# A change to a kernel

A Trainium2 kernel in raw Bass. Each change is traced through the code before it is run; then its result is given, and at the end why.

## The inputs

From the reference program:

~~~python
kernel_name = 'mk_xattn_ffn_d1_seqx_r4_41db5a'
~~~

The reference program's inputs, by name, type and shape:

~~~text
x: float32 [8, 256, 256]
ctx_1024: float32 [8, 120, 256]
mask_SxS2_bk1: bool [256, 120]
mask_BxS2_bf0: bool [8, 120]
L0_xattn_Wq: float32 [256, 256]
L0_xattn_bq: float32 [256]
L0_xattn_Wk: float32 [256, 256]
L0_xattn_bk: float32 [256]
L0_xattn_Wv: float32 [256, 256]
L0_xattn_bv: float32 [256]
L0_xattn_Wo: float32 [256, 256]
L0_xattn_bo: float32 [256]
L0_ffn_router_w: float32 [256, 8]
L0_ffn_router_b: float32 [8]
L0_ffn_expert_w: float32 [8, 256, 256]
L0_ffn_expert_b: float32 [8, 256]
~~~

## The kernel

This version passes the check below. Parts that the changes do not touch are left out, as marked.

~~~python
from contextlib import ExitStack
import concourse.bass as bass
from concourse import mybir
F32 = mybir.dt.float32
F32R = mybir.dt.float32r
BF16 = mybir.dt.bfloat16
U8 = mybir.dt.uint8
U32 = mybir.dt.uint32
I32 = mybir.dt.int32
ALU = mybir.AluOpType
ACT = mybir.ActivationFunctionType
AX_X = mybir.AxisListType.X
P = 128
BIG = float(2 ** 100)
EPS = 1e-5
def xattn_moe_kernel(nc, x, ctx_in, masks_in, pads_in, Wq, Wk, Wv, Wo, bq_bk, bv, bo,
                     router_w, router_b, expert_w, expert_b, out):
    B, T, D = x.shape
    S = 120
    Q = 30
    E = router_w.shape[1]
    H = 16
    DK = D // H
    SCALE = 1.0 / float(DK) ** 0.5
    KC = D // P
    TH = T // P
    G = 4
    NQ = H // G
    NP = TH * 2
    NF = 8
    NT = B * TH
    NJ = S // Q
    FB = (0, 5, B)
    NSP = [(FB[p + 1] - FB[p]) * TH for p in range(2)]
    NBP = [n + E - 1 for n in NSP]
    NB = sum(NBP)
    HR = 20
    CW = D + 4
    C_GATE, C_ID, C_MEAN, C_DEV = D, D + 1, D + 2, D + 3
    NS = max(NSP)
    CAPR = P + NS * P
    U0 = CAPR // P
    es = ExitStack()
    bias_d = nc.dram_tensor("expert_bias_parts", [2, E, D], F32).ap()
    rows_d = [nc.dram_tensor(f"rows_by_expert_{p}", [E * CAPR, CW], F32).ap() for p in range(2)]
    out_rows = out.rearrange("b t d -> (b t) d")
    with es:
        def sb(name, shape, dt=F32):
            return es.enter_context(nc.sbuf_tensor(name, shape, dt))
        def sem(name):
            return es.enter_context(nc.semaphore(name))
# ... lines 52 to 141 left out
        ps = [es.enter_context(nc.psum_tensor(f"ps{i}", [P, 512], F32)) for i in range(4)]
        two = [es.enter_context(nc.psum_tensor(f"two{i}", [P, 2, 512], F32)) for i in range(2)]
        TR, PJ, OV = ps[0], ps[1], ps[3]
        SC = [two[r // 2][:, r % 2, :] for r in range(4)]
        RT = ps[2]
# ... lines 147 to 150 left out
        def tile_row(r):
            return slice(32 * r, 32 * r + 32)
        def keys_of(ap):
            return ap.rearrange("p (j q) -> p j q", j=NJ)[:, :, 0:Q]
        NCONST = 19
        NLATE = 12
        S_ = {}
        def s(name):
            if name not in S_:
                S_[name] = sem(name)
            return S_[name]
        for n in ("d_w0 d_w1 d_w2 d_w3 d_e d_bqk d_mk d_kp d_bv d_bias d_z0 d_z1 d_c0 d_c1 d_sc0 d_sc1 d_ebs d_ebp "
                  "c_pool c_nm c_late c_ebp c_warm c_dve c_va v_bv a_T a_mk a_kbH a_kbL "
                  "g_r1 g_r2 p_xT p_q p_k p_v p_st p_pv p_mx p_T p_ot p_on p_op p_hT p_lg "
                  "v_kp a_xT a_qH a_kH a_exp a_oT a_hT a_hn a_le "
                  "v_ve1 v_xn v_qL v_kL v_va v_mx v_on v_x1 v_ve2 v_nb v_lc v_oh "
                  "a_ov v_bo p_rk v_slot v_be a_eb v_eb p_bT a_bT a_ob p_by v_by "
                  "dve").split() + [f"d_x{b}" for b in range(B)] + [f"d_hb{i}" for i in range(HR)] + [f"d_o{i}" for i in range(HR)]:
            s(n)
        block = es.enter_context(nc.Block())
        ITER = range(-1, B)
        def phase(b):
            return int(b >= FB[1])
        def phase_of_block(j):
            return int(j >= NBP[0])
        def place_in_cum(t):
            return t + phase(t // TH)
        def hidden_bank(b):
            return PJk if B - 3 <= b < B - 1 else TRk
        TURN = [SC[0][:, 0:D], SC[1][:, 0:D]]
        PROD = [SC[2][:, 0:D], SC[3][:, 0:D], OV[:, 0:D]]
        def tiles(b):
            return slice(TH * b, TH * b + TH)
        @block.sync
        def _(sp):
            def load(b):
                sp.dma_start(xr[:, tiles(b), 0:D], x[b].rearrange("(h p) d -> p h d", p=P)).then_inc(s(f"d_x{b}"), 16)
            load(0)
            sp.dma_start(ctxs[:, 0, :, :], ctx_in[:, 0, :, :]).then_inc(s("d_c0"), 16)
            sp.dma_start(bqk[:, :, :], bq_bk).then_inc(s("d_bqk"), 16)
            sp.dma_start(am8[:, :], masks_in).then_inc(s("d_mk"), 16)
            load(1)
            sp.wait_ge(s("c_pool"), 1)
            for r in range(NP):
                sp.dma_start(kp8[32 * r + Q:32 * r + Q + 1, :, :], pads_in).then_inc(s("d_kp"), 16)
            sp.dma_start(bv_b[:, :], bv.partition_broadcast(P)).then_inc(s("d_bv"), 16)
            sp.dma_start(rb_b[:, :], router_b.partition_broadcast(P)).then_inc(s("d_bias"), 16)
            sp.dma_start(eb[:, :], expert_b).then_inc(s("d_bias"), 16)
            sp.dma_start(r_nat[:, :, :], router_w.rearrange("(k p) e -> p k e", p=P)).then_inc(s("d_bias"), 16)
            sp.dma_start(bo_b[:, :], bo.partition_broadcast(P)).then_inc(s("d_bias"), 16)
            sp.wait_ge(s("d_w2"), 16)
            for b in range(2, B):
                load(b)
            for k in range(KC):
                sp.dma_start(ew[:, k, :, :], expert_w.rearrange("e (k p) d -> k p e d", p=P)[k]).then_inc(s("d_e"), 16)
            sp.wait_ge(s("c_dve"), 2)
            zeros = zer[:, :].unsqueeze(1).to_broadcast([P, E, CW])
            sp.dma_start(rows_d[0].rearrange("(e r) d -> r e d", e=E)[0:P], zeros).then_inc(s("d_z0"), 16)
            sp.wait_ge(s("a_eb"), 1)
            sp.wait_ge(s("v_eb"), 1)
            sp.dma_start(bias_d.rearrange("n e d -> e n d"), ebs[:, :, :].bitcast(F32)).then_inc(s("d_ebs"), 16)
            sp.wait_ge(s("d_ebs"), 16)
            sp.wait_ge(s("c_ebp"), 2 + E // 2)
            for n in range(2):
                sp.dma_start(ebp[n:n + 1, :, :].bitcast(F32), bias_d[n:n + 1]).then_inc(s("d_ebp"), 16)
            sp.dma_start(rows_d[1].rearrange("(e r) d -> r e d", e=E)[0:P], zeros).then_inc(s("d_z1"), 16)
            rows = {}
            def load_addresses(p, n):
                some = range(n, min(n + 4, NBP[p]))
                _, values = nc.values_load_multi_w_load_instructions(
                    ra[0:1, p, some.start:some.stop], (mybir.EngineType.SP,), min_val=0, max_val=E * CAPR - P,
                    skip_runtime_bounds_check_because="a block starts at most CAPR - P rows into its expert's range")
                rows.update(zip(some, values))
            def load_block(j):
                p = phase_of_block(j)
                n = j - NBP[0] * p
                if n % 4 == 0 and n:
                    load_addresses(p, n)
                if j >= HR:
                    sp.wait_ge(s(f"d_o{j % HR}"), 16 * (j // HR))
                sp.dma_start(hb[:, j % HR, :], rows_d[p][bass.ds(rows[n], P), :]).then_inc(s(f"d_hb{j % HR}"), 16)
            for p in range(2):
                sp.wait_ge(s("v_be"), 2 * p + 1)
                load_addresses(p, 0)
                sp.wait_ge(s(f"d_z{p}"), 16)
                sp.wait_ge(s(f"d_sc{p}"), 16 * NSP[p])
                for j in range(NBP[p]):
                    load_block(NBP[0] * p + j)
            for i in range(HR):
                sp.wait_ge(s(f"d_o{i}"), 16 * len([j for j in range(NB) if j % HR == i]))
        @block.gpsimd
        def _(pool):
# ... lines 243 to 267 left out
            for e in range(2):
                pool.tensor_copy(keys_of(msel[:, e, :]),
                                 idq[:, e:e + 1].unsqueeze(2).to_broadcast([P, NJ, Q])).then_inc(c, 1)
            def late_constants():
                n = s("c_late")
                pool.iota(iota8[:, :], pattern=[[1, E]], base=0, channel_multiplier=0,
                          allow_small_or_imprecise_dtypes=True).then_inc(n, 1)
                pool.memset(utri[:, :], 1.0).then_inc(n, 1)
                pool.memset(tri8[:, :, :], 1.0).then_inc(n, 1)
                pool.memset(onesb[:, :], 1.0).then_inc(n, 1)
                pool.iota(j128[:, :, :], pattern=[[CAPR, E], [P, NS]], base=P, channel_multiplier=0,
                          allow_small_or_imprecise_dtypes=True).then_inc(n, 1)
                pool.iota(jrow[:, :], pattern=[[P, NBP[0]]], base=0, channel_multiplier=0,
                          allow_small_or_imprecise_dtypes=True).then_inc(n, 1)
                pool.iota(jblk[:, :], pattern=[[1, NBP[0]]], base=0, channel_multiplier=0,
                          allow_small_or_imprecise_dtypes=True).then_inc(n, 1)
                for p in range(2):
                    pool.iota(cum[:, TH * FB[p] + p, :], pattern=[[U0, E]], base=1, channel_multiplier=0,
                              allow_small_or_imprecise_dtypes=True).then_inc(n, 1)
                pool.iota(xr[:, :, C_ID].bitcast(I32), pattern=[[P, NT]], base=0, channel_multiplier=1).then_inc(n, 1)
                pool.wait_ge(n, NLATE - 2)
                pool.affine_select(out=utri[:, :], in_=utri[:, :], compare_op=ALU.is_gt, fill=0.0,
                                   base=0, pattern=[[1, P]], channel_multiplier=-1).then_inc(n, 1)
                pool.affine_select(out=tri8[:, :, :], in_=tri8[:, :, :], compare_op=ALU.is_ge, fill=0.0,
                                   base=0, pattern=[[1, E], [-1, E]], channel_multiplier=0).then_inc(n, 1)
            def bias_operands():
                n = s("c_ebp")
                pool.memset(oner[:, :].bitcast(F32), 0.0).then_inc(n, 1)
                for e in range(0, E, 2):
                    pool.memset(ebp[:, e:e + 2, :].bitcast(F32), 0.0).then_inc(n, 1)
                pool.wait_ge(n, 1)
                pool.memset(oner[0:2, :].bitcast(F32), 1.0).then_inc(n, 1)
            def rsqrt1(b):
                pool.wait_ge(s("v_ve1"), b + 1)
                if b >= 1:
                    pool.wait_ge(s("v_xn"), b)
                pool.tensor_tensor(rs1[:, :], ve1[:, :], mhalf[:, :], ALU.pow).then_inc(s("g_r1"), 1)
            def rsqrt2(b):
                pool.wait_ge(s("v_ve2"), b + 1)
                pool.tensor_tensor(rs2[:, tiles(b)], ve2[:, :], mhalf[:, :], ALU.pow).then_inc(s("g_r2"), 1)
            def scatter(b):
                p = phase(b)
                if b == FB[p]:
                    pool.wait_ge(s(f"d_z{p}"), 16)
                    pool.wait_ge(s("c_late"), NLATE)
                pool.wait_ge(s("v_slot"), b + 1)
                for t in range(TH * b, TH * b + TH):
                    pool.indirect_dma_start(rows_d[p], bass.IndirectOffsetOnAxis(ap=slot[:, t:t + 1], axis=0),
                                            xr[:, t, :], None).then_inc(s(f"d_sc{p}"), 16)
            def store_block(j):
                pool.wait_ge(s("v_by"), j + 1)
                pool.indirect_dma_start(out_rows, bass.IndirectOffsetOnAxis(
                    ap=hb[:, j % HR, C_ID:C_ID + 1].bitcast(U32), axis=0), ob[:, j % HR, :], None,
                    bounds_check=B * T - 1, oob_is_err=False).then_inc(s(f"d_o{j % HR}"), 16)
            rsqrt1(0)
            pool.memset(nm[:, :, :, :, :], 0.0).then_inc(s("c_nm"), 1)
            rsqrt1(1)
            for i in ITER:
                A, C = i + 2, i - 1
                if i == -1:
                    late_constants()
                if A + 1 < B:
                    rsqrt1(A + 1)
                if 0 <= i - 3:
                    if i < B - 1:
                        pool.wait_ge(s("p_st"), 2 * NP * (i + 1))
                    scatter(i - 3)
                if i == 1:
                    bias_operands()
                if 0 <= C < B:
                    rsqrt2(C)
            scatter(B - 3)
            store_block(0)
            rsqrt2(B - 1)
            for j in range(1, 4):
                store_block(j)
            scatter(B - 2)
            store_block(4)
            scatter(B - 1)
            for j in range(5, NB):
                store_block(j)
        RT_LG = RT[:, 256:256 + TH * E].rearrange("p (h e) -> p h e", h=TH)
        RT_RK = RT[:, 272:272 + TH * E].rearrange("p (h e) -> p h e", h=TH)
        RT_TOT = RT[:, 288:288 + E]
        RTb = RT[:, 0:KC * T // 2].bitcast(BF16).rearrange("p (c t) -> p c t", c=KC)
        @block.tensor
        def _(pe):
            def three(out_ap, l, r):
                n = 0
                for k in range(KC):
                    for a, c in ((l[0], r[0]), (l[0], r[1]), (l[1], r[0])):
                        n += 1
                        t = pe.matmul(out_ap, a(k), c(k), start=(n == 1), stop=(n == 3 * KC))
                return t
            def turn4(bank, src):
                for k in range(KC):
                    for h in range(TH):
                        t = pe.transpose(bank[:, k, h * P:(h + 1) * P], src(h, k), identf[:, :])
                return t
            def full(out_ap, l, r):
                for k in range(KC):
                    t = pe.matmul(out_ap, l(k), r(k), start=(k == 0), stop=(k == KC - 1))
                return t
            def a_keys(b):
                if b == 0:
                    pe.wait_ge(s("d_w1"), 16)
                pe.wait_ge(s("d_c1") if b else s("d_c0"), 16)
                for m in range(KC):
                    t = full(TR[:, m * S:(m + 1) * S], lambda k: w_nat[:, 1, k, m * P:(m + 1) * P],
                             lambda k: keys_of(ctxs[:, b, k, :]))
                t.then_inc(s("p_k"), 1)
            def a_values(b):
                if b == 0:
                    pe.wait_ge(s("d_w2"), 16)
                read("v_kL", b)
                full(TR[:, 0:D], lambda k: ctxs[:, b, k, :], lambda k: w_nat[:, 2, k, :]).then_inc(s("p_v"), 1)
            def a_x_turn(b):
                pe.wait_ge(s("v_xn"), b + 1)
                turn4(PJk, lambda h, k: xn[:, h, k * P:(k + 1) * P]).then_inc(s("p_xT"), 1)
            def a_queries(b):
                pe.wait_ge(s("a_xT"), b + 1)
                if b == 0:
                    pe.wait_ge(s("d_w0"), 16)
                for m in range(KC):
                    t = full(PJk[:, m, :], lambda k: w_nat[:, 0, k, m * P:(m + 1) * P], lambda k: xT[:, k, :])
                t.then_inc(s("p_q"), 1)
            def mx(b, h):
                if h == 0:
                    if b == 0:
                        pe.wait_ge(s("a_mk"), 3)
                    pe.wait_ge(s("v_kp"), 1 if b < 2 else 2)
                for g in range(NP // 2):
                    pair = (2 * g, 2 * g + 1)
                    if b >= 1:
                        pe.wait_ge(s("a_exp"), NP * (b - 1) + NP // 2 * h + g + 1)
                    elif h == 1:
                        pe.wait_ge(s("v_mx"), g + 1)
                    for j in range(NJ):
                        for r in pair:
                            pe.matmul(SC[r][:, 0:G * S].rearrange("p (g s) -> p g s", g=G)[:, :, j * Q:(j + 1) * Q],
                                      am[tile_row(r), j, h * P:(h + 1) * P],
                                      idb[tile_row(r), b, j * Q:(j + 1) * Q].unsqueeze(1).to_broadcast([32, G, Q]),
                                      start=(j == 0), stop=False)
                    if h == 0 and g == 0:
                        pe.wait_ge(s("a_kbH"), b + 1)
                        pe.wait_ge(s("a_qH"), KC * (b + 1))
                    for c in range(KC):
                        for r in pair:
                            t = pe.matmul(SC[r][:, c * 2 * S:(c + 1) * 2 * S], qH[tile_row(r), b % 3, c, h * P:(h + 1) * P],
# ... lines 417 to 458 left out
            def c_out_turn(b):
                pe.wait_ge(s("a_ov"), 2 * b + 2)
                for h, bank in ((1, PJ), (0, TR)):
                    if h == 0:
                        read("v_va", b + 3)
                    else:
                        read("v_x1", b - 1)
                        read("v_qL", b + 2)
                    for g in range(H // G):
                        t = pe.transpose(bank[:, g * P:(g + 1) * P], ou[:, g, h * P:(h + 1) * P], identf[:, :])
                    t.then_inc(s("p_ot"), 1)
            def c_norm_turn(b):
                pe.wait_ge(s("v_on"), TH * (b + 1))
                turn4(TRk, lambda h, k: on[:, h, k * P:(k + 1) * P]).then_inc(s("p_on"), 1)
            def c_project(b):
                pe.wait_ge(s("a_oT"), b + 1)
                if b == 0:
                    pe.wait_ge(s("d_w3"), 16)
                for h in range(TH):
                    for k in range(KC):
                        t = pe.matmul(PJk[:, h, :], oT[:, k, h * P:(h + 1) * P], w_nat[:, 3, k, :],
                                      start=(k == 0), stop=(k == KC - 1))
                t.then_inc(s("p_op"), 1)
            def c_hidden_turn(b):
                pe.wait_ge(s("a_hn"), b + 1)
                turn4(hidden_bank(b), lambda h, k: xr[:, TH * b + h, k * P:(k + 1) * P]).then_inc(s("p_hT"), 1)
            def c_logits(b):
                pe.wait_ge(s("a_hT"), b + 1)
                if b == 0:
                    pe.wait_ge(s("d_bias"), 16 * 4)
                if b >= 1:
                    pe.wait_ge(s("v_lc"), b)
                    pe.wait_ge(s("v_slot"), b)
                if b == FB[1]:
                    pe.wait_ge(s("v_be"), 2)
                for h in range(TH):
                    t = full(RT_LG[:, h, :], lambda k: hT[:, k, h * P:(h + 1) * P], lambda k: r_nat[:, k, :])
                t.then_inc(s("p_lg"), 1)
            def r_ranks(b):
                pe.wait_ge(s("v_oh"), b + 1)
                if b == 0:
                    pe.wait_ge(s("c_late"), NLATE)
                if b >= 1:
                    pe.wait_ge(s("v_slot"), b)
                for h in range(TH):
                    t = TH * b + h
                    pe.matmul(RT_RK[:, h, :], utri[:, :], oh[:, t, :], start=True, stop=False)
                    m = pe.matmul(RT_RK[:, h, :], onesb[:, :], cum[:, place_in_cum(t), :], start=False, stop=True)
                if b + 1 in FB:
                    m = pe.matmul(RT_TOT, onesb[:, :], cum[:, place_in_cum(t) + 1, :], start=True, stop=True)
                m.then_inc(s("p_rk"), 1)
            experts = {}
            def block_step(j):
                if j < NB:
                    p = phase_of_block(j)
                    n = j - NBP[0] * p
                    if n == 0:
                        pe.wait_ge(s("v_be"), 2 * p + 2)
                    if n % 4 == 0:
                        some = range(n, min(n + 4, NBP[p]))
                        _, values = nc.values_load_multi_w_load_instructions(
                            be[0:1, p, some.start:some.stop], (mybir.EngineType.PE,), min_val=0, max_val=E - 1,
                            skip_runtime_bounds_check_because="DVE takes the minimum with E - 1")
                        experts.update((NBP[0] * p + a, v) for a, v in zip(some, values))
                    pe.wait_ge(s(f"d_hb{j % HR}"), 16 * (j // HR + 1))
                    if j == 0:
                        pe.wait_ge(s("v_mx"), NP * B)
                        pe.wait_ge(s("a_exp"), NP * B)
                    if j >= 2:
                        pe.wait_ge(s("a_bT"), j - 1)
                    for k in range(KC):
                        t = pe.transpose(TURN[j % 2][:, k * P:(k + 1) * P],
                                         hb[:, j % HR, k * P:(k + 1) * P], identf[:, :])
                    t.then_inc(s("p_bT"), 1)
                if j >= 2:
                    m = j - 2
                    e = experts.pop(m)
                    pe.wait_ge(s("a_bT"), m + 1)
                    if m == 0:
                        pe.wait_ge(s("d_ebp"), 32)
                        pe.wait_ge(s("c_ebp"), 2 + E // 2)
                        pe.wait_ge(s("d_e"), 16 * KC)
                    if m >= 3:
                        pe.wait_ge(s("v_by"), m - 2)
                    prod = PROD[m % 3].rearrange("p (o d) -> p o d", o=1)
                    pe.matmul(prod, oner[:, :], ebp[:, bass.ds(e, 1), :], start=True, stop=False)
                    for k in range(KC):
                        t = pe.matmul(prod, bT[:, m % 3, k, :], ew[:, k, bass.ds(e, 1), :], start=False, stop=(k == KC - 1))
                    t.then_inc(s("p_by"), 1)
            def read(name, b, per=1):
                if 0 <= b < B:
                    pe.wait_ge(s(name), per * (b + 1))
# ... lines 551 to 553 left out
            pe.wait_ge(s("c_warm"), 1)
            keep_warm(9)
            a_keys(0)
            keep_warm(4)
            pe.wait_ge(s("c_pool"), NCONST)
            a_x_turn(0)
            keep_warm(3)
            a_queries(0)
            a_values(0)
            for i in ITER:
                A, M, C, R = i + 2, i + 1, i - 1, i - 2
                isA, isM, isS, isC, isR = (0 <= n < B for n in (A, M, i, C, R))
                for f in range(NF):
                    if f == 0:
                        if isS:
                            st(i, 0)
                        if i == -1:
                            mx(M, 0)
                            read("v_va", M)
                            a_keys(A)
                    if f == 1:
                        if isA and i >= 0:
                            a_values(A)
                        if isC:
                            c_out_turn(C)
                    if f == 2:
                        if isM and i >= 0:
                            mx(M, 0)
                    if f == 3:
                        if isS:
                            pv(i, 0)
                            pv(i, 1)
                        if isR:
                            pe.wait_ge(s("v_on"), TH * C + 2)
                            c_hidden_turn(R)
                        if i == B - 1:
                            c_norm_turn(C)
                        if isA:
                            if isC:
                                pe.wait_ge(s("v_on"), TH * C + 1)
                            read("v_qL", M)
                            a_x_turn(A)
                    if f == 4:
                        if isS:
                            st(i, 1)
                        if i == -1:
                            mx(M, 1)
                            a_values(A)
                    if f == 5:
                        if isC:
                            if isR:
                                pe.wait_ge(s("a_hT"), R + 1)
                            if i < B - 1:
                                c_norm_turn(C)
                            else:
                                c_project(C)
                        if isR and i < B - 1:
                            c_logits(R)
                        if isA:
                            a_queries(A)
                    if f == 6:
                        if isM and i >= 0:
                            mx(M, 1)
                    if f == 7:
                        if isS:
                            pv(i, 2)
                            pv(i, 3)
                        if isC and i < B - 1:
                            read("v_qL", A)
                            c_project(C)
                        if i == B - 1:
                            c_logits(R)
                        if i == 0:
                            read("v_va", A)
                            a_keys(A + 1)
                            keep_warm(4, RT)
                        if isM:
                            read("v_slot", R - 1)
                            turn_max(M)
                        if A + 1 < B and i:
                            read("v_va", A)
                            a_keys(A + 1)
                        if isR and i < B - 1:
                            if isM:
                                pe.wait_ge(s("a_T"), M + 1)
                            r_ranks(R)
            c_out_turn(B - 1)
            block_step(0)
            block_step(1)
            c_norm_turn(B - 1)
            c_hidden_turn(B - 2)
            r_ranks(B - 3)
            block_step(2)
            pe.wait_ge(s("a_hT"), B - 1)
            c_project(B - 1)
            block_step(3)
            c_logits(B - 2)
            block_step(4)
            block_step(5)
            r_ranks(B - 2)
            c_hidden_turn(B - 1)
            block_step(6)
            c_logits(B - 1)
            block_step(7)
            block_step(8)
            r_ranks(B - 1)
            for j in range(9, NB + 2):
                block_step(j)
        @block.scalar
        def _(act):
            def block_copy(m):
                act.wait_ge(s("p_bT"), m + 1)
                if m >= 3:
                    act.wait_ge(s("p_by"), m - 2)
                act.activation(bT[:, m % 3, :, :], TURN[m % 2], ACT.Copy).then_inc(s("a_bT"), 1)
            def block_residual(m):
                if m >= HR:
                    act.wait_ge(s(f"d_o{m % HR}"), 16 * (m // HR))
                row = hb[:, m % HR, :]
                act.activation(ob[:, m % HR, :], row[:, 0:D], ACT.Identity, scale=row[:, C_DEV:C_DEV + 1],
                               bias=row[:, C_MEAN:C_MEAN + 1]).then_inc(s("a_ob"), 1)
            def block_step(j):
                if j < NB:
                    block_copy(j)
                if j >= 1:
                    block_residual(j - 1)
            def exp(b, e):
                for g in range(NP // 2):
                    act.wait_ge(s("p_st"), 2 * NP * b + NP * e + 2 * g + 2)
                    if b or e:
                        act.wait_ge(s("p_pv"), NQ * b + 2 * e - 1 + g)
                    act.activation(pr[:, 2 * g:2 * g + 2, :, :], two[g][:, :, :], ACT.Exp, scale=SCALE,
                                   bias=kpf[:, b:b + 1]).then_inc(s("a_exp"), 1)
            def out_copy(b, half):
                act.wait_ge(s("p_pv"), 4 * b + 2 * half + 2)
                if b >= 1:
                    act.wait_ge(s("p_ot"), TH * b)
                act.activation(ou[:, 2 * half:2 * half + 2, :], OVg, ACT.Copy).then_inc(s("a_ov"), 1)
            def keys_high(b):
                act.wait_ge(s("p_k"), b + 1)
                if b >= 1:
                    act.wait_ge(s("v_kL"), b)
                    act.wait_ge(s("a_kbH"), b)
                for m in range(KC):
                    act.activation(kH[:, m, :], TR[:, m * S:(m + 1) * S], ACT.Identity,
                                   bias=bqk[:, 1, m:m + 1]).then_inc(s("a_kH"), 1)
            def x_high(b):
                act.wait_ge(s("p_xT"), b + 1)
                if b >= 1:
                    act.wait_ge(s("p_q"), b)
                act.activation(xT[:, :, :], PJ[:, :], ACT.Copy).then_inc(s("a_xT"), 1)
            def queries_high(b):
                act.wait_ge(s("p_q"), b + 1)
                for m in range(KC):
                    act.activation(qH[:, b % 3, m, :], PJk[:, m, :], ACT.Identity,
                                   bias=bqk[:, 0, m:m + 1]).then_inc(s("a_qH"), 1)
            def gate_exp(b):
                act.wait_ge(s("v_lc"), b + 1)
                act.activation(le[:, :, :], lc[:, :, :], ACT.Exp).then_inc(s("a_le"), 1)
            def norm_high(b):
                act.wait_ge(s("p_on"), b + 1)
                if b >= 1:
                    act.wait_ge(s("p_op"), b)
                act.activation(oT[:, :, :], TR[:, :], ACT.Copy).then_inc(s("a_oT"), 1)
            def hidden_high(b):
                act.wait_ge(s("p_hT"), b + 1)
                if b >= 1:
                    act.wait_ge(s("p_lg"), b)
                act.activation(hT[:, :, :], hidden_bank(b), ACT.Copy).then_inc(s("a_hT"), 1)
            def max_copy(b):
                act.wait_ge(s("p_T"), b + 1)
                act.activation(tX[:, b % 2, :, :], RTb, ACT.Copy).then_inc(s("a_T"), 1)
            def hidden(b):
                act.wait_ge(s("v_nb"), b + 1)
                for h in range(TH):
                    t = TH * b + h
                    a = act.activation(xr[:, t, 0:D], xr[:, t, 0:D], ACT.Identity, scale=rs2[:, t:t + 1],
                                       bias=nb2[:, t:t + 1])
                a.then_inc(s("a_hn"), 1)
# ... lines 733 to 745 left out
                    act.wait_ge(s("c_dve"), 4)
                for e in range(2):
                    a = act.activation(kbH[:, b % 3, :, e, :].rearrange("p k (j q) -> p k j q", j=NJ)[:, :, :, 0:Q],
                                       kH[:, :, :].rearrange("p k (j q) -> p k j q", j=NJ).bitcast(F32), ACT.Copy,
                                       scale=ind[:, e:e + 1])
                a.then_inc(s("a_kbH"), 1)
            def keys_masked_low(b):
                act.wait_ge(s("v_kL"), b + 1)
                for e in range(2):
                    a = act.activation(kbL[:, b % 3, :, e, :].rearrange("p k (j q) -> p k j q", j=NJ)[:, :, :, 0:Q],
                                       kL[:, b % 2, :, :].rearrange("p k (j q) -> p k j q", j=NJ), ACT.Copy,
                                       scale=ind[:, e:e + 1])
                a.then_inc(s("a_kbL"), 1)
            def split_expert_bias():
                act.wait_ge(s("d_bias"), 16 * 4)
                act.activation(ebs[:, 0, :], eb[:, :], ACT.Copy).then_inc(s("a_eb"), 1)
            act.dma_start(w_nat[:, 1, :, :], Wk).then_inc(s("d_w1"), 16)
            act.dma_start(w_nat[:, 0, :, :], Wq).then_inc(s("d_w0"), 16)
            act.wait_ge(s("c_warm"), 1)
            act.activation(lc[:, 0, 0:1], warm[:, 0:1], ACT.Exp)
            act.wait_ge(s("d_c0"), 16)
            act.dma_start(w_nat[:, 2, :, :], Wv).then_inc(s("d_w2"), 16)
            act.dma_start(ctxs[:, 1:B, :, :], ctx_in[:, 1:B, :, :]).then_inc(s("d_c1"), 16)
            act.dma_start(w_nat[:, 3, :, :], Wo).then_inc(s("d_w3"), 16)
            act.wait_ge(s("d_bqk"), 16)
            keys_high(0)
            x_high(0)
            masks()
            keys_masked_high(0)
            queries_high(0)
            keys_masked_low(0)
            for i in ITER:
                A, M, C, R = i + 2, i + 1, i - 1, i - 2
                isA, isM, isS, isC, isR = (0 <= n < B for n in (A, M, i, C, R))
                for f in range(NF):
                    if f == 0:
                        if i == -1:
                            keys_high(A)
                        if isS:
                            exp(i, 0)
                    if f == 1:
                        if isR:
                            hidden(R)
                    if f == 2:
                        if isA and i >= 0:
                            keys_masked_high(A)
                    if f == 3:
                        if isS:
                            out_copy(i, 0)
                        if isR:
                            hidden_high(R)
                        if i == B - 1:
                            norm_high(C)
                        if isA:
                            x_high(A)
                        if i == -1:
                            keys_masked_high(A)
                    if f == 4:
                        if isS:
                            exp(i, 1)
                    if f == 5:
                        if isR and i < B - 1:
                            gate_exp(R)
                        if isC and i < B - 1:
                            norm_high(C)
                        if isA:
                            queries_high(A)
                    if f == 7:
                        if isS:
                            out_copy(i, 1)
                        if i == B - 1:
                            gate_exp(R)
                        if i == -1:
                            max_copy(M)
                        if isA:
                            keys_masked_low(A)
                        if isM and i >= 0:
                            max_copy(M)
                        if A + 1 < B:
                            keys_high(A + 1)
                        if i == 0:
                            split_expert_bias()
            block_step(0)
            block_step(1)
            hidden(B - 2)
            norm_high(B - 1)
            hidden_high(B - 2)
            block_step(2)
            block_step(3)
            block_step(4)
            hidden(B - 1)
            gate_exp(B - 2)
            block_step(5)
            hidden_high(B - 1)
            block_step(6)
            block_step(7)
            gate_exp(B - 1)
            for j in range(8, NB + 1):
                block_step(j)
        @block.vector
        def _(v):
            cnt = [0]
            def link(ins):
                cnt[0] += 1
                ins.then_inc(s("dve"), 1)
                v.wait_ge(s("dve"), cnt[0])
            v.memset(warm[:, :], 1.0).then_inc(s("c_warm"), 1)
            v.memset(zer[:, :], 0.0).then_inc(s("c_dve"), 1)
            v.wait_ge(s("c_dve"), 1)
            v.memset(zer[:, C_ID:C_ID + 1].bitcast(U32), 2 * B * T).then_inc(s("c_dve"), 1)
            v.memset(done[:, :, 0:1], 1.0).then_inc(s("c_dve"), 1)
            def ln_stats(b, stt, mvt, vet, name):
                for h in range(TH):
                    i = v.bn_stats(stt[:, h, :], xr[:, TH * b + h, 0:D])
                link(i)
                for h in range(TH):
                    i = v.bn_aggr(mvt[:, h, :], stt[:, h, :])
                link(i)
                v.tensor_scalar(vet[:, :], mvt[:, :, 1], EPS, None, ALU.add).then_inc(s(name), 1)
            def ln1_stats(b):
                v.wait_ge(s(f"d_x{b}"), 16)
                if b >= 1:
                    v.wait_ge(s("g_r1"), b)
                    v.wait_ge(s("v_xn"), b)
                ln_stats(b, st1, mv1, ve1, "v_ve1")
            def ln1_apply(b):
                v.wait_ge(s("g_r1"), b + 1)
                if b >= 1:
                    v.wait_ge(s("p_xT"), b)
                for h in range(TH):
                    i = v.tensor_scalar(xn[:, h, :], xr[:, TH * b + h, 0:D], mv1[:, h, 0:1], rs1[:, h:h + 1],
                                        ALU.subtract, ALU.mult)
                i.then_inc(s("v_xn"), 1)
            def output_bias(b):
                if b == 0:
                    v.wait_ge(s("d_bias"), 16 * 4)
                v.wait_ge(s("v_xn"), b + 1)
                v.tensor_tensor(xr[:, tiles(b), 0:D], xr[:, tiles(b), 0:D],
                                bo_b[:, :].unsqueeze(1).to_broadcast([P, TH, D]), ALU.add).then_inc(s("v_bo"), 1)
            def keys_low(bn):
                v.wait_ge(s("a_kH"), KC * (bn + 1))
                if bn >= 2:
                    v.wait_ge(s("a_kbL"), bn - 1)
                for m in range(KC):
                    i = v.scalar_tensor_tensor(out=kL[:, bn % 2, m, :], in0=TR[:, m * S:(m + 1) * S],
                                               scalar=bqk[:, 1, m:m + 1], in1=kH[:, m, :].bitcast(F32),
                                               op0=ALU.add, op1=ALU.subtract)
                i.then_inc(s("v_kL"), 1)
            def padded_keys(lo, hi):
                v.tensor_tensor(idb[:, lo:hi, :].rearrange("p b (j q) -> p (b j) q", j=NJ),
                                kp8[:, lo:hi, :].rearrange("p b (j q) -> p (b j) q", j=NJ),
                                idq[:, 0:Q].unsqueeze(1).to_broadcast([P, (hi - lo) * NJ, Q]), ALU.add).then_inc(s("v_kp"), 1)
            def keys_of_a_batch():
                v.tensor_reduce(keys_in[:, :], idq[:, 0:Q], AX_X, ALU.add).then_inc(s("c_va"), 1)
                v.wait_ge(s("c_va"), 1)
                v.tensor_copy(va[:, :, :, 1, :].rearrange("p n h d -> p (n h) d"),
                              keys_in[:, 0:1].unsqueeze(2).to_broadcast([P, 3 * H, DK])).then_inc(s("c_va"), 1)
                v.wait_ge(s("d_bv"), 16)
                v.tensor_scalar(bv_b[:, :], bv_b[:, :], keys_in[:, 0:1], None, ALU.mult).then_inc(s("v_bv"), 1)
                v.wait_ge(s("v_bv"), 1)
            def values(bn):
                v.wait_ge(s("p_v"), bn + 1)
                if bn >= 3:
                    v.wait_ge(s("p_pv"), NQ * (bn - 2))
                v.tensor_tensor(va[:, bn % 3, :, 0, :], TR[:, 0:D].rearrange("p (h d) -> p h d", h=H),
                                bv_b[:, :].rearrange("p (h d) -> p h d", h=H), ALU.add).then_inc(s("v_va"), 1)
            def empty_rows(b):
                v.wait_ge(s("v_mx"), NP * (b + 1))
                link(v.tensor_scalar(mg[:, :], nm[:, b % 2, :, 0, 0], BIG / 2, None, ALU.is_lt))
                link(v.reciprocal(mr[:, :], mg[:, :]))
                link(v.tensor_tensor(nanf[:, b % 2, :], mg[:, :], mr[:, :], ALU.mult))
            def queries_low(bn):
# ... lines 918 to 924 left out
                i.then_inc(s("v_qL"), 1)
            def route_logits(b):
                v.wait_ge(s("p_lg"), b + 1)
                link(v.tensor_tensor(lg[:, :, :], RT_LG,
                                     rb_b[:, :].unsqueeze(1).to_broadcast([P, TH, E]), ALU.add))
                for h in range(TH):
                    i = v.max(mx8[:, h, :], lg[:, h, :])
                link(i)
                v.tensor_tensor(lc[:, :, :], lg[:, :, :], mx8[:, :, 0:1].to_broadcast([P, TH, E]),
                                ALU.subtract).then_inc(s("v_lc"), 1)
                for h in range(TH):
                    i = v.max_index(ix8[:, h, :], mx8[:, h, :], lg[:, h, :])
                link(i)
                link(v.tensor_scalar(ixf[:, :], ix8[:, :, 0], float(E - 1), None, ALU.min))
            def route_choice(b):
                for h in range(TH):
                    i = v.tensor_scalar(oh[:, TH * b + h, :], iota8[:, :], ixf[:, h:h + 1], None, ALU.is_equal)
                link(i)
                for h in range(TH):
                    t = TH * b + h
                    c = place_in_cum(t)
                    i = v.tensor_tensor(cum[:, c + 1, :], cum[:, c, :], oh[:, t, :], ALU.add)
                    if h == 0:
                        link(i)
                i.then_inc(s("v_oh"), 1)
                v.wait_ge(s("a_le"), b + 1)
                link(v.tensor_reduce(sm[:, :], le[:, :, :], AX_X, ALU.add))
                v.reciprocal(xr[:, tiles(b), C_GATE], sm[:, :])
            def slots(b):
                v.wait_ge(s("p_rk"), b + 1)
                link(v.tensor_tensor(rk[:, :, :], RT_RK, oh[:, tiles(b), :], ALU.mult))
                v.tensor_reduce(slot[:, tiles(b)], rk[:, :, :], AX_X, ALU.max).then_inc(s("v_slot"), 1)
            def block_counts(p):
                if p == 0:
                    v.wait_ge(s("a_T"), B)
                link(v.tensor_copy(tot[:, :], RT_TOT))
                link(v.tensor_tensor(cmpn[:, :, :], tot[:, :].unsqueeze(2).to_broadcast([P, E, NS]), j128[:, :, :], ALU.is_gt))
                link(v.tensor_reduce(nblk[:, :], cmpn[:, :, :], AX_X, ALU.add))
                link(v.tensor_tensor(trin[:, :, :], tri8[:, :, :], nblk[:, :].unsqueeze(1).to_broadcast([P, E, E]), ALU.mult))
                link(v.tensor_reduce(endb[:, :], trin[:, :, :], AX_X, ALU.add))
# ... lines 965 to 976 left out
            def block_experts(p):
                n = NBP[p]
                link(v.tensor_reduce(bef[:, 0:n], done[:, 0:n, 1:E + 1], AX_X, ALU.add))
                v.tensor_scalar(be[:, p, 0:n], bef[:, 0:n], float(E - 1), None, ALU.min).then_inc(s("v_be"), 1)
# ... lines 981 to 990 left out
            def normalise(b):
                if b >= 1:
                    v.wait_ge(s("p_on"), b)
                o4 = [bank[:, :].rearrange("p (n z d) -> p n z d", n=H, z=2) for bank in (TR, PJ)]
                for n, h in enumerate((1, 0)):
                    v.wait_ge(s("p_ot"), TH * b + n + 1)
                    link(v.reciprocal(rd[:, h, :], o4[h][:, :, 1, 0]))
                    v.scalar_tensor_tensor(out=on[:, h, :].rearrange("p (n d) -> p n d", n=H), in0=o4[h][:, :, 0, :],
                                           scalar=nanf[:, b % 2, h:h + 1],
                                           in1=rd[:, h, :].unsqueeze(2).to_broadcast([P, H, DK]),
                                           op0=ALU.mult, op1=ALU.mult).then_inc(s("v_on"), 1)
            def residual(b):
                v.wait_ge(s("p_op"), b + 1)
                v.wait_ge(s("v_bo"), b + 1)
                v.tensor_tensor(xr[:, tiles(b), 0:D], xr[:, tiles(b), 0:D], PJk, ALU.add).then_inc(s("v_x1"), 1)
                v.wait_ge(s("v_x1"), b + 1)
                if b >= 1:
                    v.wait_ge(s("v_nb"), b)
                ln_stats(b, st2, xr[:, tiles(b), C_MEAN:C_MEAN + 2], ve2, "v_ve2")
            def hidden_offset(b):
                v.wait_ge(s("g_r2"), b + 1)
                v.tensor_tensor(xr[:, tiles(b), C_DEV], ve2[:, :], rs2[:, tiles(b)], ALU.mult)
                v.scalar_tensor_tensor(out=nb2[:, tiles(b)], in0=xr[:, tiles(b), C_MEAN], scalar=-1.0, in1=rs2[:, tiles(b)],
                                       op0=ALU.mult, op1=ALU.mult).then_inc(s("v_nb"), 1)
# ... lines 1015 to 1019 left out
            def block_step(j):
                if j >= 2:
                    block_out(j - 2)
# ... lines 1023 to 1026 left out
            v.wait_ge(s("d_bqk"), 16)
            keys_low(0)
            ln1_stats(1)
            v.wait_ge(s("d_kp"), 16 * NP)
            padded_keys(0, 2)
            keys_of_a_batch()
            queries_low(0)
            values(0)
            ln1_apply(1)
            for i in ITER:
                A, M, C, R = i + 2, i + 1, i - 1, i - 2
                isA, isM, isS, isC, isR = (0 <= n < B for n in (A, M, i, C, R))
                for f in range(NF):
                    if f == 0:
                        if i == -1:
                            maxima(M, 0)
                            keys_low(A)
                        if 0 <= R - 1:
                            slots(R - 1)
                        if isR:
                            hidden_offset(R)
                    if f == 1:
                        if isA and i >= 0:
                            values(A)
                        if isC:
                            normalise(C)
                        if i == B - 1:
                            block_counts(0)
                            block_rows(0)
                            block_experts(0)
                    if f == 2:
                        if isM and i >= 0:
                            maxima(M, 0)
                    if f == 4:
                        if i == -1:
                            maxima(M, 1)
                            values(A)
                        if isS:
                            output_bias(i)
                        if A + 1 < B:
                            ln1_stats(A + 1)
                    if f == 5:
                        if isR and i < B - 1:
                            if R == 0:
                                v.wait_ge(s("c_late"), NLATE)
                            route_logits(R)
                        if A + 1 < B:
                            ln1_apply(A + 1)
                        if isA and i:
                            queries_low(A)
                    if f == 6:
                        if isM and i >= 0:
                            maxima(M, 1)
                        if i == 0:
                            queries_low(A)
                    if f == 7:
                        if isR and i < B - 1:
                            route_choice(R)
                        if isC:
                            residual(C)
                        if i == B - 1:
                            route_logits(R)
                        if A + 1 < B:
                            keys_low(A + 1)
                        if isM:
                            empty_rows(M)
                        if i == 0:
                            padded_keys(2, B)
                            v.wait_ge(s("a_eb"), 1)
                            v.tensor_tensor(ebs[:, 1, :], eb[:, :], ebs[:, 0, :].bitcast(F32),
                                            ALU.subtract).then_inc(s("v_eb"), 1)
            normalise(B - 1)
            hidden_offset(B - 2)
            route_choice(B - 3)
            slots(B - 3)
            block_step(2)
            residual(B - 1)
            block_step(3)
            hidden_offset(B - 1)
            route_logits(B - 2)
            route_choice(B - 2)
            block_step(4)
            block_step(5)
            slots(B - 2)
            block_step(6)
            route_logits(B - 1)
            block_step(7)
            route_choice(B - 1)
            block_step(8)
            slots(B - 1)
            block_step(9)
            block_counts(1)
            block_step(10)
            block_rows(1)
            block_step(11)
            block_step(12)
            block_experts(1)
            for j in range(13, NB + 2):
                block_step(j)
_OUTS = [((8, 256, 256), 'float32')]
def _tiles(a):
    return a.reshape(a.shape[0] // P, P, -1).transpose(1, 0, 2)
def _layouts(np, inputs):
    i = {n.replace("L0_xattn_", "").replace("L0_ffn_", ""): np.asarray(a) for n, a in inputs.items()}
    D, H = i["Wq"].shape[0], 16
    DK = D // H
    heads = [4 * (2 * e + r // 2) + 2 * (r % 2) + c for c in range(2) for r in range(4) for e in range(2)]
    rows = [DK * h + d for h in heads for d in range(DK)]
    ctx = i["ctx_1024"].transpose(2, 0, 1)
    B, S = ctx.shape[1:]
    NJ, Q = 4, 30
    ctx = ctx.reshape(D // P, P, B, NJ, Q).transpose(1, 2, 0, 3, 4)
    ctx = np.concatenate([ctx, np.zeros_like(ctx[..., 0:2])], -1).reshape(P, B, D // P, P)
    T = i["mask_SxS2_bk1"].shape[0]
    attn = np.zeros((4, 32, NJ, T), np.uint8)
    attn[:, 0:Q] = i["mask_SxS2_bk1"].T.reshape(NJ, Q, T).transpose(1, 0, 2)
    keys = np.zeros((NJ, 32, B), np.uint8)
    keys[:, 0:Q] = i["mask_BxS2_bf0"].T.reshape(NJ, Q, B)
    pads = np.asarray(i["mask_BxS2_bf0"], np.uint8).reshape(1, B, S)
    biases = np.stack([_tiles(i[n][rows].reshape(-1, 1))[:, :, 0] for n in ("bq", "bk")], 1)
    return {"x": i["x"], "ctx": ctx, "masks": np.concatenate([attn.reshape(P, -1), keys.reshape(P, B)], 1), "pads": pads, "Wq": _tiles(i["Wq"].T[:, rows]),
            "Wk": _tiles(i["Wk"].T[:, rows]), "Wv": _tiles(i["Wv"].T), "Wo": _tiles(i["Wo"].T), "bq_bk": biases,
            "bv": i["bv"], "bo": i["bo"], "router_w": i["router_w"], "router_b": i["router_b"],
            "expert_w": i["expert_w"], "expert_b": i["expert_b"]}
def kernel(**inputs):
    import numpy as _np
    import concourse.bacc as _bacc
    from concourse import mybir as _mybir
    from concourse.bass_utils import run_bass_kernel_spmd as _run
    nc = _bacc.Bacc("TRN2", target_bir_lowering=False, num_devices=1)
    arrays, args = {}, []
    for name, a in _layouts(_np, inputs).items():
        a = _np.ascontiguousarray(a)
        arrays[f"in_{name}_dram"] = a
        args.append(nc.dram_tensor(f"in_{name}_dram", a.shape, _mybir.dt.from_np(a.dtype), kind="ExternalInput").ap())
    for i, (shape, dtype) in enumerate(_OUTS):
        dt = _mybir.dt.from_np(_np.dtype(dtype))
        args.append(nc.dram_tensor(f"out_{i}_dram", shape, dt, kind="ExternalOutput").ap())
    xattn_moe_kernel(nc, *args)
    r = _run(nc, [arrays], core_ids=[0])
    return r.results[0]["out_0_dram"]
~~~

## The check

Each version is built for the chip and then run in the instruction-level simulator with its race detector on. The run must end, and the outputs must be finite and agree with the reference within bounds. A version can fail by a data race, a semaphore race, a deadlock, NaN or inf, wrong values, a read of memory that it has not written, or a refusal by the build. The simulator fills memory that was never written with NaN and refuses most reads of bytes that still belong to an earlier tile. The race detector takes semaphore waits and drains, with what follows from them, as order. Queue order serves between TensorE's matmuls and transposes, except in the row-tile case below; on another engine it does not order a compute instruction's write after an earlier compute instruction's read, whatever the distance. It also counts as data races, when nothing orders them, two engines on one PSUM bank and 32-partition quadrant, reads included; two matmuls from different row tiles of one tiling mode into one bank and quadrant; and two Pool instructions in which different Q7 cores both read or both write the same 16 partitions, the cores being counted from each operand's start partition. A wait on an engine's compute instruction covers its earlier compute instructions. Most reads of SBUF or PSUM bytes last written under another tensor's name are refused, padding included.

## Change 1, to the kernel above

~~~diff
--- before.py
+++ after.py
@@ -336,12 +336,13 @@
                     bias_operands()
                 if 0 <= C < B:
                     rsqrt2(C)
+            store_block(0)
+            store_block(1)
             scatter(B - 3)
-            store_block(0)
             rsqrt2(B - 1)
-            for j in range(1, 4):
-                store_block(j)
+            store_block(2)
             scatter(B - 2)
+            store_block(3)
             store_block(4)
             scatter(B - 1)
             for j in range(5, NB):
@@ -622,6 +623,8 @@
                             read("v_qL", A)
                             c_project(C)
                         if i == B - 1:
+                            block_step(0)
+                            block_step(1)
                             c_logits(R)
                         if i == 0:
                             read("v_va", A)
@@ -638,26 +641,26 @@
                                 pe.wait_ge(s("a_T"), M + 1)
                             r_ranks(R)
             c_out_turn(B - 1)
-            block_step(0)
-            block_step(1)
+            block_step(2)
+            pe.wait_ge(s("v_on"), TH * (B - 1) + 1)
+            c_hidden_turn(B - 2)
             c_norm_turn(B - 1)
-            c_hidden_turn(B - 2)
+            block_step(3)
             r_ranks(B - 3)
-            block_step(2)
             pe.wait_ge(s("a_hT"), B - 1)
             c_project(B - 1)
-            block_step(3)
+            block_step(4)
             c_logits(B - 2)
-            block_step(4)
             block_step(5)
+            block_step(6)
             r_ranks(B - 2)
             c_hidden_turn(B - 1)
-            block_step(6)
+            block_step(7)
             c_logits(B - 1)
-            block_step(7)
             block_step(8)
+            block_step(9)
             r_ranks(B - 1)
-            for j in range(9, NB + 2):
+            for j in range(10, NB + 2):
                 block_step(j)
         @block.scalar
         def _(act):
@@ -814,6 +817,8 @@
                         if isS:
                             out_copy(i, 1)
                         if i == B - 1:
+                            block_step(0)
+                            block_step(1)
                             gate_exp(R)
                         if i == -1:
                             max_copy(M)
@@ -825,22 +830,21 @@
                             keys_high(A + 1)
                         if i == 0:
                             split_expert_bias()
-            block_step(0)
-            block_step(1)
             hidden(B - 2)
+            block_step(2)
+            hidden_high(B - 2)
             norm_high(B - 1)
-            hidden_high(B - 2)
-            block_step(2)
             block_step(3)
             block_step(4)
+            block_step(5)
+            gate_exp(B - 2)
             hidden(B - 1)
-            gate_exp(B - 2)
-            block_step(5)
+            block_step(6)
             hidden_high(B - 1)
-            block_step(6)
             block_step(7)
+            block_step(8)
             gate_exp(B - 1)
-            for j in range(8, NB + 1):
+            for j in range(9, NB + 1):
                 block_step(j)
         @block.vector
         def _(v):
@@ -1095,33 +1099,34 @@
                             v.wait_ge(s("a_eb"), 1)
                             v.tensor_tensor(ebs[:, 1, :], eb[:, :], ebs[:, 0, :].bitcast(F32),
                                             ALU.subtract).then_inc(s("v_eb"), 1)
+            hidden_offset(B - 2)
             normalise(B - 1)
-            hidden_offset(B - 2)
+            block_step(2)
             route_choice(B - 3)
+            block_step(3)
             slots(B - 3)
-            block_step(2)
             residual(B - 1)
-            block_step(3)
+            block_step(4)
+            route_logits(B - 2)
             hidden_offset(B - 1)
-            route_logits(B - 2)
             route_choice(B - 2)
-            block_step(4)
             block_step(5)
             slots(B - 2)
             block_step(6)
+            block_step(7)
             route_logits(B - 1)
-            block_step(7)
+            block_step(8)
             route_choice(B - 1)
-            block_step(8)
+            block_step(9)
             slots(B - 1)
-            block_step(9)
+            block_step(10)
             block_counts(1)
-            block_step(10)
+            block_step(11)
             block_rows(1)
-            block_step(11)
             block_step(12)
+            block_step(13)
             block_experts(1)
-            for j in range(13, NB + 2):
+            for j in range(14, NB + 2):
                 block_step(j)
 _OUTS = [((8, 256, 256), 'float32')]
 def _tiles(a):
~~~

### Trace

1. The hunks in order.
 - Pool tail: `store_block(0)` and `store_block(1)` precede `scatter(B - 3)`; store 2 follows `rsqrt2(B - 1)`, and stores 3 and 4 follow `scatter(B - 2)`. Touches `v_by`, `v_slot`, `g_r2`, `d_sc1`, `d_o*`.
 - TensorE, f == 7 of the last trip: `block_step(0)` and `(1)` before `c_logits(R)`. Touches banks SC[0], SC[1], `p_bT`, `d_hb0/1`, `v_be`.
 - TensorE tail: later block steps move one place earlier; `c_hidden_turn(B - 2)` (bank PJ) goes before `c_norm_turn(B - 1)` (bank TR), under a new wait `v_on >= TH * (B - 1) + 1`.
 - ScalarE, f == 7: steps 0 and 1 before `gate_exp(R)`. Touches `bT`, `ob`, `a_bT`, `a_ob`.
 - ScalarE tail: `hidden_high(B - 2)` before `norm_high(B - 1)`, `gate_exp(B - 2)` before `hidden(B - 1)`, steps advanced.
 - VectorE tail: `hidden_offset(B - 2)` before `normalise(B - 1)`, `route_logits(B - 2)` before `hidden_offset(B - 1)`, steps advanced.
 The bodies of `block_out`, `block_rows`, `keep_warm`, `maxima`, `turn_max`, `queries_low`, `masks` and `keys_masked_high` are wholly or partly left out.

2. Constants: B = 8, TH = 2, NP = 4, HR = 20. FB = (0, 5, 8) gives NSP = [10, 6]. With E = 8, as `iota8` and the 8-wide maxima suggest, NBP = [17, 13] and NB = 30. Each block step must appear once per engine. TensorE: 0, 1 in the loop, then 2 to 9, then `range(10, 32)`. ScalarE: 0, 1, then 2 to 8, then `range(9, 31)`. VectorE: 2 to 13, then `range(14, 32)`. Pool stores: 0, 1, 2, 3, 4, 5 onward. Complete and ascending.

3. Can TensorE stop for ever at `block_step(0)` in trip 7? It needs `v_be >= 2` and `d_hb0 >= 16`. VectorE makes the first at f == 1 of trip 7, after `normalise(6)`, whose `p_ot` comes from `c_out_turn(6)` at f == 1. `block_counts(0)` needs `a_T >= 8`, from `max_copy(7)` in trip 6. The load needs `d_sc0 >= 160`: Pool runs `scatter(4)` in trip 7 on `v_slot >= 5`, from `slots(4)` at VectorE f == 0, fed by `r_ranks(4)` in trip 6. Pool reaches that scatter before `rsqrt2(6)`. None of this needs anything later on TensorE, so the wait is met.

4. Are SC[0] and SC[1] free that early? `block_step(0)` waits for `v_mx >= 32` and `a_exp >= 32`. `exp(b, e)` adds two per call, so 32 is reached at `exp(7, 1)`, f == 4, after both halves of `two` were read. The maxima contribute NP per batch by the printed counts. The neighbouring `pv(7, 2)` and `pv(7, 3)` feed OV, read by `out_copy`; TURN lies elsewhere. PROD[2] is OV, first written in step 4; `c_out_turn(7)` has by then waited for `a_ov >= 16`, hence for `out_copy(7, 1)`.

5. PJ is the risky bank. `c_out_turn(7)` writes h = 1 to PJ, then h = 0 to TR. The old sequence waited for `v_on >= 16` before `c_hidden_turn(6)`; the new one waits for 15. Which half is the fifteenth? `for n, h in enumerate((1, 0))` takes h = 1 first: the linked reciprocal reads PJ, then the `scalar_tensor_tensor` reads PJ and increments `v_on` from 14 to 15. Both PJ reads are therefore complete at 15. `hidden_bank(6)` is PJk since 5 <= 6 < 7. VectorE may still be reading TR, a different bank. `c_norm_turn(7)` itself waits for 16 before writing TR.

6. Does `c_project(7)` overwrite PJ too soon? `pe.wait_ge(s("a_hT"), B - 1)` demands 7, and `hidden_high(6)` gives the seventh increment after reading PJ. It also waits for `a_oT >= 8`, from `norm_high(7)`. ScalarE runs `hidden_high(6)` then `norm_high(7)`, matching TensorE's `p_hT` then `p_on`, so no cycle forms there.

7. `c_hidden_turn(7)` writes TR. It waits for `a_hn >= 8`, given by ScalarE's `hidden(7)` after `norm_high(7)`. A wait on the later ScalarE instruction covers the earlier TR read.

8. Is `hidden_offset(6)` safe before `normalise(7)`? It waits for `g_r2 >= 7`, from `rsqrt2(6)` inside Pool's trip 7, fed by `residual(6)` at f == 7. `residual(7)` still overwrites `ve2` only after `v_nb >= 7`. ScalarE's `hidden(6)` waits for that `v_nb`, so `xr`, `rs2` and `nb2` are ordered.

9. RT bank. `r_ranks(5)` waits for `v_oh >= 6`, which follows the `RT_LG` read. `c_logits(6)` waits for `v_lc >= 6` and `v_slot >= 6`; the slot increment follows the linked `RT_RK` read. The same pair guards batch 7 at `v_slot >= 7` and `v_oh >= 8`. `c_logits(5)` retains `v_be >= 2` against the RT_TOT read.

10. `lc` and `le`: `route_logits(6)` overwrites `lc` after `route_choice(5)` waited for `a_le >= 6`. `gate_exp(6)` overwrites `le` after `v_lc >= 7`, which comes after the linked reduction of `le`. `ixf` is consumed by `route_choice(6)` before `route_logits(7)`.

11. Early tail progress. TensorE step 2 needs `a_bT >= 1`, from ScalarE f == 7 on `p_bT >= 1`. ScalarE's `gate_exp(5)` then needs `v_lc >= 6`, available because `c_logits(5)` follows TensorE steps 0 and 1 and needs no later ScalarE work. VectorE step 2 needs product 0 from TensorE step 2 and residual 0 from ScalarE step 1. Pool stores 0 and 1 need `v_by` of 1 and 2, from VectorE steps 2 and 3, both before `residual(7)`. Does `rsqrt2(7)` sit behind a circular wait? `scatter(5)` needs `v_slot >= 6`, from `slots(5)` before `residual(7)`; store 2, which needs VectorE step 4, comes after `rsqrt2(7)`. No circle.

12. Middle of the tail. VectorE `route_choice(6)` needs `a_le >= 7`; ScalarE reaches `gate_exp(6)` after step 5, which needs `p_bT >= 6` and `p_by >= 3`. TensorE step 5 issues its transposes after `c_logits(6)` and needs `a_bT >= 4`; its product 3 needs `v_by >= 1`. Step 6 needs `a_bT >= 5` and `v_by >= 2`. `r_ranks(6)` needs `v_oh >= 7`, incremented before the `a_le` wait. All are satisfied in advance.

13. Later: TensorE step 7 follows `c_hidden_turn(7)`, needing `hidden(7)`, which needs `hidden_offset(7)`, already passed on VectorE. `c_logits(7)` needs `hidden_high(7)`, after ScalarE step 6, which needs only `p_bT >= 7`. ScalarE step 8 needs `p_bT >= 9` and `p_by >= 6`, supplied by TensorE steps 8 and 7, before `gate_exp(7)`. TensorE step 9 needs `a_bT >= 8` and `v_by >= 5`; VectorE step 6 gives the latter. `r_ranks(7)` needs `v_oh >= 8`; `slots(7)` then follows VectorE step 9.

14. The second phase begins at block 17, needing `v_be >= 4`. VectorE reaches `block_experts(1)` after step 13 (block 11), inside phase 0. Pool's `scatter(7)` follows store 4, `v_by >= 5`, from VectorE step 6. Rows for phase 1 are loaded after `d_sc1 >= 96`. No block needs a later scatter. `bT` reuse keeps `p_by >= m - 2`, and `hb` and `ob` reuse keep `d_o`.

15. Forecast: the waits form no cycle, and the moved PSUM writes remain ordered. The riskiest new access is `c_hidden_turn(6)` into PJ after only half of `normalise(7)`; `pe.wait_ge(s("v_on"), TH * (B - 1) + 1)` closes it because h = 1 is normalised first. Left-out bodies leave a small residue of doubt. The version is expected to pass.

Verdict before the run: it passes the check (chance of passing: 88 in 100).

### Result

The version passed the check. It also gave the right result on a Trainium2 chip.

## Why change 1 passed

A near version failed with a data race:

~~~text
PsumBankConflict: PSUM bank conflict (core 0): PE WRITE(ps1) and the earlier DVE READ(ps1) both use PSUM bank 1, partitions 0-31, and nothing orders them: the earlier instruction is DVE instruction #352 and engine PE is only synchronized with DVE instructions through #350.
[cut]
~~~

From that version to this one:

~~~diff
--- before.py
+++ after.py
@@ -643,4 +643,5 @@
             c_out_turn(B - 1)
             block_step(2)
+            pe.wait_ge(s("v_on"), TH * (B - 1) + 1)
             c_hidden_turn(B - 2)
             c_norm_turn(B - 1)
~~~

The weakest place is `c_hidden_turn(B - 2)`. It writes PJ (`ps1`), since `hidden_bank(6)` is PJk, and `normalise(7)` has just read that bank.

Its own wait, `a_hn >= 7`, does not order the pair: `hidden_offset(B - 2)`, which feeds `hidden(6)`, now runs before `normalise(B - 1)`.

In the kernel before the change, `hidden_offset(B - 2)` followed `normalise(B - 1)`, and `c_norm_turn(B - 1)`, with `v_on >= 16`, preceded the hidden turn on TensorE.

The added `pe.wait_ge(s("v_on"), TH * (B - 1) + 1)` asks for 15. `enumerate((1, 0))` takes h = 1 first, whose bank is PJ, and the fifteenth increment sits on its second PJ read; the linked reciprocal before it is finished too. TR may still be in use, but `c_norm_turn` waits for 16 itself.

The near version lacks only that line. The message reports a PE write and DVE read #352 on `ps1`, with PE synchronized through #350. The read is likely one of `normalise(7)` with h = 1, and #350 likely the end of `hidden_offset(6)`.

The deciding rule, from the check's text, the message and the Trainium skill's PSUM page, is that two engines on one bank and quadrant need an ordering wait.

The trace in hindsight. Step 5 decided it: the fifteenth `v_on` increment falls after both PJ reads. Step 13 is false where it says ScalarE step 6 "needs only `p_bT >= 7`": `block_copy(6)` also waits for `p_by >= 4`, since m = 6 is at least 3. Product 3 comes from TensorE step 5, ahead of `c_hidden_turn(7)`, so no cycle follows.

Step 3 rests on the left-out `block_rows` for the first `v_be` increment; step 4 on the left-out `maxima`; steps 11 to 13 on the left-out `block_out` for `v_by`. The run settles those doubts, as the check passed and the chip gave the right result.

To carry over. When a PSUM write moves ahead of a wait that covered a bank's readers, and the reader's engine is reordered too, check whether the remaining waits still follow the last read of that bank. A partial count is enough only if the reading order puts that bank's reads first.
